# A change to a kernel

A Trainium2 kernel in Tile for eight cores. Each change is traced through the code before it is run; then its result is given, and at the end why.

## The inputs

From the reference program:

~~~python
kernel_name = 'mk_recurrent_d2_jaxref_r8_622134'
~~~

The reference program's inputs, by name, type and shape, before any split over the cores:

~~~text
L0_attn_x: bfloat16 [16, 256, 256]
L0_attn_nu_log: bfloat16 [32]
L0_attn_theta_log: bfloat16 [32]
L0_attn_B_re: bfloat16 [32, 256]
L0_attn_B_im: bfloat16 [32, 256]
L0_attn_C_re: bfloat16 [256, 32]
L0_attn_C_im: bfloat16 [256, 32]
L0_attn_D: bfloat16 [256]
L0_ffn_proj1: bfloat16 [1024, 256]
L0_ffn_proj1_bias: bfloat16 [1024]
L0_ffn_proj2: bfloat16 [256, 1024]
L0_ffn_proj2_bias: bfloat16 [256]
L0_ffn_gate_w: bfloat16 [256, 8]
L1_attn_Wq: bfloat16 [256, 3072]
L1_attn_Wkv_a: bfloat16 [256, 128]
L1_attn_kv_norm_w: bfloat16 [64]
L1_attn_Wkv_b: bfloat16 [64, 4096]
L1_attn_Wo: bfloat16 [2048, 256]
L1_ffn_base_w: bfloat16 [256, 256]
L1_ffn_base_b: bfloat16 [256]
L1_ffn_router_w: bfloat16 [8, 256]
L1_ffn_router_b: bfloat16 [8]
L1_ffn_lora_A: bfloat16 [8, 256, 16]
L1_ffn_lora_B: bfloat16 [8, 16, 256]
~~~

## The kernel

This version passes the check below.

~~~python
import ml_dtypes
import numpy as np
import concourse.bass as bass
import concourse.tile as tile
from concourse import mybir
from concourse.libnrt import PhysicalAddress
from concourse.replica_groups import get_dma_mask_from_physical, logical_to_physical_core_id
F32 = mybir.dt.float32
BF = mybir.dt.bfloat16
ACT = mybir.ActivationFunctionType
ALU = mybir.AluOpType
AX = mybir.AxisListType
MUL, ADD, SUB = ALU.mult, ALU.add, ALU.subtract
PI = float(np.pi)
SCALE = float(1.0 / np.sqrt(192.0))
MAGIC = 12582912.0
C1 = 6.28125
C2 = float(2 * np.pi - 6.28125)
CORES = ("core_a", "core_b", "hbm")
GROUP = [list(range(8))]
def input_shard_spec():
    return {
        "L0_attn_x": (CORES, None, None),
        "L1_attn_Wq": (None, CORES),
        "L1_attn_Wkv_b": (None, CORES),
        "L1_attn_Wo": (CORES, None),
    }
class _InOrder:
    def __init__(self, tc, engine):
        self.tc, self.engine, self.on = tc, engine, False
    def __getattr__(self, name):
        emit = getattr(self.engine, name)
        def call(*args, **kwargs):
            ins = emit(*args, **kwargs)
            if self.on:
                self.tc.keep_in_program_order(ins)
            return ins
        return call
def _consts():
    bf = ml_dtypes.bfloat16
    ident = np.eye(128, dtype=np.float32)
    src = np.array([0] * 32 + [1] * 32 + [0] * 32 + [1] * 32)
    dst = np.array([0] * 32 + [1] * 32 + [1] * 32 + [0] * 32)
    lane = np.arange(128) % 32
    dup = ((src[:, None] == dst[None, :]) & (lane[:, None] == lane[None, :])).astype(np.float32)
    one = np.zeros((128, 128), dtype=np.float32)
    one[0] = 1.0
    freqs = 1.0 / 10000.0 ** (np.arange(0, 64, 2, dtype=np.float32) / np.float32(64.0))
    t = np.arange(256, dtype=np.float32)
    ang = (t[:, None] * freqs[None, :].astype(np.float32)).astype(np.float64)
    cos, sin = np.cos(ang), np.sin(ang)
    cosT = np.concatenate([cos.T] * 4, axis=0)
    sinT = np.concatenate([sin.T, -sin.T] * 2, axis=0)
    first = np.concatenate([ident, dup, one], axis=1).astype(bf)
    trig = np.concatenate([cosT, sinT], axis=1).astype(bf)
    tok = np.stack([np.concatenate([cos, cos], 1), np.concatenate([sin, sin], 1)], axis=1)
    tok = tok.reshape(2, 128, 2, 64).transpose(1, 2, 0, 3).reshape(128, 256).astype(np.float32)
    return first, trig, tok
def kernel(tc, ins, outs):
    nc = tc.nc
    out = outs[0]
    first_np, trig_np, tok_np = _consts()
    first_d = nc.inline_tensor(first_np, name="cfirst")
    trig_d = nc.inline_tensor(trig_np, name="ctrig")
    tok_d = nc.inline_tensor(tok_np, name="ctok")
    V, S, G, T = (_InOrder(tc, e) for e in (nc.vector, nc.scalar, nc.gpsimd, nc.tensor))
    with (
        tc.tile_pool(name="w", bufs=1) as w,
        tc.tile_pool(name="wk", bufs=2) as wk,
        tc.tile_pool(name="ps", bufs=2, space=bass.MemoryType.PSUM) as ps,
    ):
        def sb(shape, dt, name):
            return w.tile(shape, dt, name=name)
        def pa(shape, dt=F32, name="pa"):
            return ps.tile(list(shape), dt, name=name, tag="a", bufs=4)
        def pS(shape, dt=F32, name="pS"):
            return ps.tile(list(shape), dt, name=name, tag="S", bufs=2)
        x = sb([128, 4, 256], BF, "x")
        xv = ins["L0_attn_x"][:].rearrange("b (t p) d -> p (b t) d", p=128)
        cb = sb([128, 384], BF, "cb")
        ident, dup, one = cb[:, 0:128], cb[:, 128:256], cb[:, 256:384]
        vec = sb([10, 128], BF, "vec")
        dummy = sb([128, 1], F32, "dummy")
        V.memset(dummy[:], 0.0)
        heat = sb([128, 512], BF, "heat")
        V.memset(heat[:], 0.0)
        ph = pS((128, 2, 512))
        def warm(n, pin=True):
            for i in range(n):
                ins = T.matmul(ph[:, i % 2, :], heat[:, 0:128], heat[:], start=True, stop=True)
                if pin:
                    tc.keep_in_program_order(ins)
        warm(7, False)
        vec2 = sb([2, 32], BF, "vec2")
        nc.sync.dma_start(x[:, 0:2], xv[:, 0:2])
        nc.scalar.dma_start(cb[:], first_d[:])
        nc.sync.dma_start(vec2[0:1, :], ins["L0_attn_theta_log"][:].unsqueeze(0))
        nc.scalar.dma_start(vec2[1:2, :], ins["L0_attn_nu_log"][:].unsqueeze(0))
        nc.sync.dma_start(x[:, 2:4], xv[:, 2:4])
        S.activation(dummy[:], dummy[:], ACT.Exp)
        p1 = sb([128, 8, 256], BF, "p1")
        nc.sync.dma_start(p1[:], ins["L0_ffn_proj1"][:].rearrange("(t p) e -> p t e", p=128))
        G.dma_start(vec[0:8, :], ins["L0_ffn_proj1_bias"][:].rearrange("(t p) -> t p", p=128))
        G.dma_start(vec[8:10, :], ins["L0_attn_D"][:].rearrange("(t p) -> t p", p=128))
        bb = sb([64, 256], BF, "bb")
        nc.scalar.dma_start(bb[0:32, :], ins["L0_attn_B_re"][:])
        nc.scalar.dma_start(bb[32:64, :], ins["L0_attn_B_im"][:])
        wqs = sb([128, 2, 384], BF, "wqs")
        nc.sync.dma_start(wqs[:], ins["L1_attn_Wq"][:].rearrange("(t p) e -> p t e", p=128))
        kvb = sb([64, 512], BF, "kvb")
        nc.sync.dma_start(kvb[:], ins["L1_attn_Wkv_b"][:])
        wos = sb([128, 2, 256], BF, "wos")
        nc.sync.dma_start(wos[:], ins["L1_attn_Wo"][:].rearrange("(h p) e -> p h e", p=128))
        p2 = sb([128, 2, 1024], BF, "p2")
        nc.sync.dma_start(p2[:], ins["L0_ffn_proj2"][:].rearrange("(t p) h -> p t h", p=128))
        cc = sb([128, 2, 64], BF, "cc")
        nc.sync.dma_start(cc[:, :, 0:32], ins["L0_attn_C_re"][:].rearrange("(t p) n -> p t n", p=128))
        nc.sync.dma_start(cc[:, :, 32:64], ins["L0_attn_C_im"][:].rearrange("(t p) n -> p t n", p=128))
        rows = sb([128, 520], BF, "rows")
        tt = sb([128, 256], F32, "tt")
        G.iota(tt[:], [[1, 256]], base=0, channel_multiplier=0, allow_small_or_imprecise_dtypes=True)
        G.memset(rows[:], 0.0)
        nc.sync.dma_start(rows[0:1, 0:256], ins["L0_ffn_proj2_bias"][:].unsqueeze(0))
        wkva = sb([128, 2, 128], BF, "wkva")
        nc.sync.dma_start(wkva[:], ins["L1_attn_Wkv_a"][:].rearrange("(t p) e -> p t e", p=128))
        tg = sb([128, 2, 256], BF, "tg")
        nc.sync.dma_start(tg[:].rearrange("p c t -> p (c t)"), trig_d[:])
        tok = sb([128, 2, 2, 64], F32, "tok")
        nc.sync.dma_start(tok[:].rearrange("p c t n -> p (c t n)"), tok_d[:])
        kvw = sb([128, 64], BF, "kvw")
        nc.sync.dma_start(kvw[:], ins["L1_attn_kv_norm_w"][:].partition_broadcast(128))
        bw = sb([128, 2, 256], BF, "bw")
        nc.sync.dma_start(bw[:], ins["L1_ffn_base_w"][:].rearrange("(t p) e -> p t e", p=128))
        rw = sb([8, 256], BF, "rw")
        nc.sync.dma_start(rw[:], ins["L1_ffn_router_w"][:])
        nc.sync.dma_start(rows[0:1, 256:512], ins["L1_ffn_base_b"][:].unsqueeze(0))
        nc.sync.dma_start(rows[0:1, 512:520], ins["L1_ffn_router_b"][:].unsqueeze(0))
        la = sb([128, 2, 8, 16], BF, "la")
        for k in range(2):
            nc.sync.dma_start(la[:, k], ins["L1_ffn_lora_A"][:, k * 128:(k + 1) * 128, :].rearrange("e p r -> p e r"))
        lb = sb([128, 256], BF, "lb")
        nc.sync.dma_start(lb[:], ins["L1_ffn_lora_B"][:].rearrange("e r d -> (e r) d"))
        nhalf = sb([128, 2], F32, "nhalf")
        V.memset(nhalf[:], -0.5)
        half = sb([128, 1], F32, "half")
        V.memset(half[:], 0.5)
        off = sb([128, 1], F32, "off")
        V.memset(off[0:64], 0.25)
        V.memset(off[64:128], 0.0)
        sgn = sb([128, 1], F32, "sgn")
        V.memset(sgn[0:96], 1.0)
        V.memset(sgn[96:128], -1.0)
        def transpose_batch(src, dst, nm):
            p = pa([128, 2, 256], BF, nm)
            for k in range(2):
                for i in range(2):
                    T.transpose(p[:, k, i * 128:(i + 1) * 128], src[:, i, k * 128:(k + 1) * 128], ident)
            V.tensor_copy(dst[:], p[:])
        xnT = [sb([128, 2, 256], BF, f"xnT{b}") for b in range(2)]
        p1T = sb([128, 2, 1024], BF, "p1T")
        vT = sb([128, 10], F32, "vT")
        tn = sb([128, 2], F32, "tn")
        vb = sb([128, 8], F32, "vb")
        sm = sb([128, 8], F32, "sm")
        rn = sb([128, 4], F32, "rn")
        trig1 = sb([128, 256], F32, "trig1")
        trig2 = sb([128, 256], F32, "trig2")
        trn = sb([128, 256], F32, "trn")
        rt = sb([128, 256], F32, "rt")
        bT = sb([128, 2, 128], BF, "bT")
        p2T = sb([128, 8, 256], BF, "p2T")
        ccx = sb([128, 2, 128], BF, "ccx")
        cT = sb([128, 256], BF, "cT")
        dD = sb([128, 2, 128], BF, "dD")
        pay = sb([128, 3, 256], BF, "pay")
        wt = sb([128, 8, 768], BF, "wt")
        wka = sb([128, 2, 128], BF, "wka")
        l0n = {}
        xns = [wk.tile([128, 2, 256], BF, name="xn") for b in range(2)]
        for b in range(2):
            l0n[b] = [wk.tile([128, 2, n], F32, name=nm) for nm, n in (("l0st", 6), ("l0mv", 2), ("l0rs", 1))]
        def l0_bn(b, i):
            V.bn_stats(l0n[b][0][:, i, :], x[:, 2 * b + i, :])
        def l0_aggr(b, i):
            V.bn_aggr(l0n[b][1][:, i, :], l0n[b][0][:, i, :])
        def l0_rstd(b):
            st, mv, rs = l0n[b]
            V.tensor_scalar(rs[:, :, 0], mv[:, :, 1], 1e-5, None, ADD)
            G.tensor_tensor(rs[:, :, 0], rs[:, :, 0], nhalf[:], ALU.pow)
        def l0_apply(b, i):
            st, mv, rs = l0n[b]
            V.tensor_scalar(xns[b][:, i, :], x[:, 2 * b + i, :], mv[:, i, 0:1], rs[:, i, 0:1], SUB, MUL)
        def l0_xt(b):
            transpose_batch(xns[b], xnT[b], "xnTp")
        def p1_transpose(k):
            p = pa((128, 1024), BF)
            for h in range(8):
                T.transpose(p[:, h * 128:(h + 1) * 128], p1[:, h, k * 128:(k + 1) * 128], ident)
            if k:
                V.tensor_copy(p1T[:, k, :], p[:])
            else:
                S.copy(p1T[:, k, :], p[:])
        def vec_columns():
            vp = pa((128, 10), BF)
            T.transpose(vp[:], vec[:], ident[0:10, 0:10])
            V.tensor_copy(vT[:], vp[:])
        def gelu_bias():
            V.scalar_tensor_tensor(vb[:], trig2[:, 0:8], 0.0, vT[:, 0:8], MUL, ADD)
        def phase_load():
            vr = sb([2, 4, 32], BF, "vr")
            V.tensor_copy(vr[:], vec2[:].unsqueeze(1).to_broadcast([2, 4, 32]))
            vp = pS((128, 2), BF)
            T.transpose(vp[:], vr[:].rearrange("p a n -> p (a n)"), ident[0:2, 0:2])
            V.tensor_copy(tn[:], vp[:])
            S.activation(sm[:, 3:4], tn[:, 0:1], ACT.Exp)
            S.activation(sm[:, 0:1], tn[:, 1:2], ACT.Exp)
        def phase_step(n):
            if n == 0:
                V.tensor_scalar(rn[:, 0:1], sm[:, 3:4], 1.0 / (2 * PI), None, MUL)
                V.tensor_scalar(sm[:, 1:2], sm[:, 0:1], 1.0, None, ADD)
                S.activation(sm[:, 2:3], sm[:, 1:2], ACT.Exp, scale=-1.0)
                S.activation(dummy[:], sm[:, 2:3], ACT.Sin)
            elif n == 1:
                V.tensor_scalar(rn[:, 1:2], rn[:, 0:1], MAGIC, MAGIC, ADD, SUB)
            elif n == 2:
                V.scalar_tensor_tensor(rn[:, 2:3], rn[:, 1:2], -C1, sm[:, 3:4], MUL, ADD)
            elif n == 3:
                V.scalar_tensor_tensor(rn[:, 3:4], rn[:, 1:2], -C2, rn[:, 2:3], MUL, ADD)
            elif n == 4:
                V.tensor_scalar(sm[:, 4:5], rn[:, 3:4], 1.0 / (2 * PI), None, MUL)
            elif n == 5:
                V.tensor_scalar(trig2[:], tt[:], sm[:, 4:5], off[:], MUL, ADD)
            elif n == 6:
                V.tensor_scalar(trn[:], trig2[:], MAGIC, MAGIC, ADD, SUB)
            else:
                V.tensor_tensor(trig2[:], trig2[:], trn[:], SUB)
                S.activation(trig2[:], trig2[:], ACT.Sin, scale=6.283185)
                S.activation(dummy[:], trig2[:, 0:1], ACT.Gelu)
        def decay_small():
            V.tensor_tensor(sm[:, 5:6], sm[:, 2:3], sm[:, 2:3], MUL)
            V.tensor_scalar(sm[:, 5:6], sm[:, 5:6], -1.0, 1.0, MUL, ADD)
            V.tensor_scalar(sm[:, 5:6], sm[:, 5:6], 0.0, None, ALU.max)
            G.tensor_tensor(sm[:, 5:6], sm[:, 5:6], half[:], ALU.pow)
            G.tensor_scalar(rt[:], tt[:], 0.0, sm[:, 2:3], MUL, ADD)
        def decay_big():
            V.tensor_tensor(sm[:, 6:7], sm[:, 5:6], sgn[:], MUL)
            V.tensor_scalar(trig1[:], trig2[:], sm[:, 6:7], None, MUL)
        def b_transpose():
            p = pa((128, 2, 64), BF)
            for k in range(2):
                T.transpose(p[:, k, :], bb[:, k * 128:(k + 1) * 128], ident[0:64, 0:64])
            V.tensor_copy(bT[:, :, 0:64], p[:])
            V.tensor_copy(bT[:, :, 64:96], p[:, :, 32:64])
            V.tensor_copy(bT[:, :, 96:128], p[:, :, 0:32])
        def p2_transpose(e):
            p = pa((128, 8, 128), BF)
            for h in range(8):
                T.transpose(p[:, h, :], p2[:, e, h * 128:(h + 1) * 128], ident)
            V.tensor_copy(p2T[:, :, e * 128:(e + 1) * 128], p[:])
        def c_transpose():
            G.tensor_copy(ccx[:, :, 0:32], cc[:, :, 0:32])
            G.tensor_scalar(ccx[:, :, 32:64], cc[:, :, 32:64], -1.0, None, MUL)
            G.tensor_scalar(ccx[:, :, 64:96], cc[:, :, 0:32], -1.0, None, MUL)
            G.tensor_scalar(ccx[:, :, 96:128], cc[:, :, 32:64], -1.0, None, MUL)
            p = pa((128, 256), BF)
            for k in range(2):
                T.transpose(p[:, k * 128:(k + 1) * 128], ccx[:, k, :], ident)
            V.tensor_scalar(cT[:], p[:], 0.5, None, MUL)
            for k in range(2):
                G.tensor_scalar(dD[:, k, :], ident, vT[:, 8 + k:9 + k], 0.5, MUL, MUL)
        fold = sb([128, 768], BF, "fold")
        def fold_weights():
            for k in range(2):
                G.tensor_copy(pay[:, 1, k * 128:(k + 1) * 128].rearrange("p (h j i) -> p h j i", h=2, j=2),
                              wqs[:, k, :].rearrange("p (h x) -> p h x", h=2)[:, :, 128:192].rearrange("p h (i j) -> p h j i", j=2))
            p = pa((128, 768), BF)
            for hh in range(2):
                for k in range(2):
                    T.transpose(p[:, hh * 256 + k * 128:hh * 256 + (k + 1) * 128], wqs[:, k, hh * 192:hh * 192 + 128], ident)
            for j in range(4):
                T.transpose(p[:, 512 + j * 64:576 + j * 64], kvb[:, j * 128:(j + 1) * 128], ident[0:64, 0:64])
            V.tensor_copy(fold[:], p[:])
        def fold_send():
            p = pa((128, 2, 256))
            for k in range(2):
                for hh in range(2):
                    T.matmul(p[:, 0, k * 128 + hh * 64:k * 128 + hh * 64 + 64], fold[:, hh * 256 + k * 128:hh * 256 + (k + 1) * 128],
                             fold[:, 512 + 2 * hh * 64:576 + 2 * hh * 64], start=True, stop=True)
            for hh in range(2):
                T.matmul(p[hh * 64:hh * 64 + 64, 1, :], fold[:, 576 + 2 * hh * 64:640 + 2 * hh * 64], wos[:, hh, :], start=True, stop=True)
            l0n["pay"] = p
        def pay_send():
            V.tensor_copy(pay[:, 0:3:2, :], l0n["pay"][:])
            with tc.collective(replica_groups=GROUP, shared_outs=[wt[:]], sems=1) as cx0:
                inc = cx0.remote_dma_broadcast_einops(wt[:], pay[:].rearrange("p a c -> p (a c)"), remote_sem=cx0.sems[0], repeat="R p f -> S p R f")
                cx0.wait_inc(cx0.sems[0], inc, acquire=[wt[:]])
        def l1_wka():
            G.tensor_scalar(kvw8[:], kvw[:], 8.0, None, MUL)
            G.tensor_copy(wka[:, :, 0:64], wkva[:, :, 0:64])
            G.tensor_copy(wka[:, :, 64:128].rearrange("p k (j i) -> p k j i", j=2), wkva[:, :, 64:128].rearrange("p k (i j) -> p k j i", j=2))
        def half_silu(fs):
            ts = [wk.tile([128, 256], F32, name="glt", bufs=4) for f in fs]
            us = [wk.tile([128, 256], F32, name="glu", bufs=6) for f in fs]
            for t, f in zip(ts, fs):
                S.activation(t[:], f, ACT.Tanh, scale=0.5)
            for t, u, f in zip(ts, us, fs):
                V.scalar_tensor_tensor(u[:], t[:], 1.0, f, ADD, MUL)
            return us
        x1 = sb([128, 4, 256], F32, "x1")
        every = [[sb([128, 8, 512], BF, "every0")], [sb([128, 8, 256], BF, f"every1{n}") for n in range(2)]]
        hTs, vvs, xmT, xlT, pps, xms = {}, {}, {}, {}, {}, {}
        def l0_hidden(b, h2):
            if h2 == 0:
                hTs[b] = wk.tile([128, 8, 256], BF, name="hT")
            hT = hTs[b]
            p = pa((128, 2, 256))
            for j in range(2):
                h = 2 * h2 + j
                for k in range(2):
                    T.matmul(p[:, j, :], p1T[:, k, h * 128:(h + 1) * 128], xnT[b][:, k, :], start=k == 0, stop=k == 1)
            for j in range(2):
                h = 2 * h2 + j
                S.activation(hT[:, h, :], p[:, j, :], ACT.Gelu, bias=vb[:, h:h + 1])
        def l0_scan(b):
            pu = pS((128, 2, 512))
            for k in range(2):
                T.matmul(pu[:, 0, 0:256], bT[:, k, :], xnT[b][:, k, :], start=k == 0, stop=k == 1)
            uu = wk.tile([128, 256], BF, name="uu")
            V.tensor_tensor(uu[:], pu[:, 0, 0:256], trig1[:], MUL)
            pps[b] = (pu, uu)
        def l0_scan2(b):
            pu, uu = pps[b]
            T.matmul(pu[:, 1, 0:256], dup, uu[:], start=True, stop=True)
            gg = wk.tile([128, 256], F32, name="gg")
            V.tensor_tensor_scan(gg[:], rt[:], pu[:, 1, 0:256], 0.0, MUL, ADD)
            vv = wk.tile([128, 256], BF, name="vv")
            l0n["gg", b] = gg
            vvs[b] = vv
        def l0_scan3(b):
            V.tensor_tensor(vvs[b][:], l0n["gg", b][:], trig2[:], MUL)
        def l0_out(b, j):
            pps[b, j] = pa((128, 512))
            pp, hT, vv = pps[b, j], hTs[b], vvs[b]
            ts = slice(j * 128, (j + 1) * 128)
            f = pp[:, 0:256]
            y = pp[:, 256:512]
            T.matmul(f, one, rows[:, 0:256], start=True, stop=False)
            for h in range(8):
                T.matmul(f, hT[:, h, ts], p2T[:, h, :], start=False, stop=h == 7)
            T.matmul(y, vv[:, ts], cT[:], start=True, stop=False)
            for k in range(2):
                T.matmul(y[:, k * 128:(k + 1) * 128], xnT[b][:, k, ts], dD[:, k, :], start=False, stop=k == 1)
        def l0_tail(b):
            xms[b] = [wk.tile([128, 2, 256], BF, name="xm"), wk.tile([128, 2, 256], F32, name="xf"), wk.tile([128, 2, 256], BF, name="xl"),
                      wk.tile([128, 2, 6], F32, name="l1st"), wk.tile([128, 2, 2], F32, name="l1mv"), wk.tile([128, 2, 2], F32, name="l1rs"),
                      [wk.tile([128, 256], F32, name="glu", bufs=6) for j in range(2)]]
        def tail_step(b, *steps):
            xm, xf, xl, st, mv, rs, us = xms[b]
            for n, j in steps:
                i = 2 * b + j
                u, f, y = us[j], pps[b, j][:, 0:256], pps[b, j][:, 256:512]
                if n == 9:
                    l0n["t", j] = wk.tile([128, 256], F32, name="glt", bufs=4)
                    S.activation(l0n["t", j][:], f, ACT.Tanh, scale=0.5)
                elif n == 0:
                    t = l0n["t", j]
                    V.scalar_tensor_tensor(u[:], t[:], 1.0, f, ADD, MUL)
                elif n == 1:
                    V.tensor_tensor(u[:], u[:], y, MUL)
                elif n == 2:
                    V.tensor_tensor(x1[:, i, :], u[:], x[:, i, :], ADD)
                elif n == 3:
                    V.bn_stats(st[:, j, :], x1[:, i, :])
                elif n == 4:
                    V.bn_aggr(mv[:, j, :], st[:, j, :])
                elif n == 5:
                    V.tensor_scalar(rs[:, j, 0:1], mv[:, j, 1:2], 1e-5, None, ADD)
                    G.tensor_tensor(rs[:, j, 0:1], rs[:, j, 0:1], nhalf[:, 0:1], ALU.pow)
                elif n == 6:
                    V.tensor_scalar(xm[:, j, :], x1[:, i, :], mv[:, j, 0:1], rs[:, j, 0:1], SUB, MUL)
                elif n == 7:
                    V.tensor_scalar(rs[:, :, 0], mv[:, :, 1], 1e-5, None, ADD)
                    G.tensor_tensor(rs[:, :, 0], rs[:, :, 0], nhalf[:], ALU.pow)
                else:
                    V.scalar_tensor_tensor(rs[:, j, 1:2], mv[:, j, 0:1], -1.0, rs[:, j, 0:1], MUL, MUL)
        def l0_xl(b):
            xm, xf, xl, st, mv, rs, us = xms[b]
            for j in range(2):
                i = 2 * b + j
                if b:
                    V.tensor_scalar(xf[:, j, :], x1[:, i, :], rs[:, j, 0:1], rs[:, j, 1:2], MUL, ADD)
                else:
                    S.activation(xf[:, j, :], x1[:, i, :], ACT.Identity, bias=rs[:, j, 1:2], scale=rs[:, j, 0:1])
                G.tensor_tensor(xl[:, j, :], xf[:, j, :], xm[:, j, :], SUB)
            xlT[b] = xl
        def l0_xmt(b):
            xmT[b] = sb([128, 2, 256], BF, f"xmT{b}")
            transpose_batch(xms[b][0], xmT[b], "xmTp")
        def l1_weights():
            p = pa((128, 2, 264), BF)
            for k in range(2):
                for o in range(2):
                    T.transpose(p[:, k, o * 128:(o + 1) * 128], bw[:, o, k * 128:(k + 1) * 128], ident)
                T.transpose(p[:, k, 256:264], rw[:, k * 128:(k + 1) * 128], ident[0:8, 0:8])
            V.tensor_copy(bwT[:], p[:])
        bwT = sb([128, 2, 264], BF, "bwT")
        res = sb([128, 4, 256], BF, "res")
        c1 = sb([128, 4, 65], BF, "c1")
        V.memset(c1[:, :, 64:65], 1.0)
        ctxT = [sb([128, 8, 256], BF, f"ctxT{b}") for b in range(2)]
        rcs = sb([128, 2, 2, 16], F32, "rcs")
        kvw8 = sb([128, 64], BF, "kvw8")
        onec = sb([128, 1], BF, "onec")
        V.memset(onec[:], 1.0)
        mid = sb([128, 512], BF, "mid")
        kTs, kcs = {}, {}
        def l1_kv(b):
            xT = xmT[b]
            pk = pS((128, 2, 128)) if b == 0 else pa((128, 2, 128))
            for i in range(2):
                for k in range(2):
                    T.matmul(pk[:, i, :], xT[:, k, i * 128:(i + 1) * 128], wka[:, k, :], start=k == 0, stop=k == 1)
            sq = wk.tile([128, 64], F32, name="sq")
            ss = wk.tile([128, 2], F32, name="ss")
            for i in range(2):
                S.activation(sq[:], pk[:, i, 0:64], ACT.Square, accum_out=ss[:, i:i + 1])
            G.tensor_scalar(ss[:], ss[:], 64.0 * 1.1920928955078125e-07, None, ADD)
            G.tensor_tensor(ss[:], ss[:], nhalf[:], ALU.pow)
            kcs[b] = (pk, ss, wk.tile([128, 2, 160], BF, name="kr"))
        def l1_kr(b):
            pk, ss, kr = kcs[b]
            m1 = wk.tile([128, 2, 64], F32, name="m1")
            m2 = wk.tile([128, 2, 64], F32, name="m2")
            V.tensor_tensor(m1[:], pk[:, :, 64:128], tok[:, 0], MUL)
            V.tensor_tensor(m2[:], pk[:, :, 64:128], tok[:, 1], MUL)
            lo, hi = slice(0, 32), slice(32, 64)
            def rep(a, n):
                return a.unsqueeze(2).to_broadcast([128, 2, n, 32])
            G.tensor_tensor(kr[:].rearrange("p i (n c) -> p i n c", c=32)[:, :, 0:5:2], rep(m1[:, :, lo], 3), rep(m2[:, :, hi], 3), SUB)
            G.tensor_tensor(kr[:].rearrange("p i (n c) -> p i n c", c=32)[:, :, 1:4:2], rep(m1[:, :, hi], 2), rep(m2[:, :, lo], 2), ADD)
        def l1_c(b):
            pk, ss, kr = kcs[b]
            for i in range(2):
                V.scalar_tensor_tensor(c1[:, 2 * b + i, 0:64], pk[:, i, 0:64], ss[:, i:i + 1], kvw8[:], MUL, MUL)
        def l1_kt(b):
            kr = kcs[b][2]
            pkT = pa((128, 2, 256), BF)
            kT = wk.tile([128, 3, 256], BF, name="kT")
            for s in range(2):
                for i in range(2):
                    T.transpose(pkT[:, s, i * 128:(i + 1) * 128], kr[:, i, s * 32:s * 32 + 128], ident)
            (V.tensor_copy if b else S.copy)(kT[:, 1:3], pkT[:])
            pcT = pa((128, 256), BF)
            for i in range(2):
                c = c1[:, 2 * b + i, 0:64]
                for e in range(2):
                    T.transpose(pcT[e * 64:e * 64 + 64, i * 128:(i + 1) * 128], c, ident)
            S.copy(kT[:, 0], pcT[:])
            kTs[b] = kT
        qs, Ps, cxs = {}, {}, {}
        def l1_q(b, hf, g2, t2=None, late=False):
            xT = xmT[b]
            if g2 == 0:
                qs[b, hf] = wk.tile([128, 3, 4, 256], BF, name="q", bufs=3)
            q = qs[b, hf]
            pr = pa((128, 2, 256))
            for j in range(2):
                r = hf * 4 + g2 * 2 + j
                for k in range(2):
                    T.matmul(pr[:, j, :], wt[:, r, 256 + k * 128:384 + k * 128], xT[:, k, :], start=k == 0, stop=k == 1)
            pq = pa((128, 2, 256))
            for j in range(2):
                r = hf * 4 + g2 * 2 + j
                for k in range(2):
                    T.matmul(pq[:, j, :], wt[:, r, k * 128:128 + k * 128], xT[:, k, :], start=k == 0, stop=k == 1)
            gs = slice(g2 * 2, g2 * 2 + 2)
            rS = wk.tile([128, 2, 256], BF, name="rS", bufs=4)
            S.copy(rS[:], pr[:])
            if late or g2:
                S.copy(q[:, 0, gs, :], pq[:])
            else:
                V.tensor_copy(q[:, 0, gs, :], pq[:])
            def rope():
                (t2 or G).tensor_tensor(q[:, 2, gs, :], rS[:], tg[:, 1].unsqueeze(1).to_broadcast([128, 2, 256]), MUL)
                V.tensor_tensor(q[:, 1, gs, :], rS[:], tg[:, 0].unsqueeze(1).to_broadcast([128, 2, 256]), MUL)
            if late:
                return rope
            rope()
        def pexp(pt):
            P = wk.tile([128, 2, 512], BF, name="P", tag="P", bufs=8)
            S.activation(P[:], pt[:], ACT.Exp, scale=SCALE)
            return P
        def l1_s(b, hf, g2, late=False):
            q, kT = qs[b, hf], kTs[b]
            st = pS((128, 2, 512))
            na = 2 if g2 < 2 else 4
            for s in range(3):
                for e in range(2):
                    es = slice(e * 64, e * 64 + 64)
                    if g2 < 2:
                        T.matmul(st[:, e, :], kT[es, s, 0:128], q[es, s, 2 * g2:2 * g2 + 2, :].rearrange("p a t -> p (a t)"), start=s == 0, stop=s == 2)
                    else:
                        T.matmul(st[:, e, :].rearrange("p (a t) -> p a t", a=4), kT[es, s, 128:256], q[es, s, :, 128:256], start=s == 0, stop=s == 2)
            def rest():
                P = pexp(st)
                d = P[:].rearrange("p e (a t) -> p e a t", a=na)[:, :, :, 0:128]
                G.affine_select(d, d, [[0, 2], [0, na], [1, 128]], ALU.is_ge, 0.0, base=0, channel_multiplier=-1)
                Ps[b, hf, g2] = P
            if late:
                return rest
            rest()
        def l1_ctx(b, hf, qt):
            if (hf, qt) == (0, 0):
                cxs[b] = wk.tile([128, 2, 16, 64], BF, name="cx")
            cx = cxs[b]
            for g2 in range(2):
                P = Ps[b, hf, g2][:].rearrange("p e (a t) -> p e a t", a=2)
                P1v = Ps[b, hf, 2][:].rearrange("p e (a t) -> p e a t", a=4)
                po = pa((128, 4, 65))
                for j in range(2):
                    for e in range(2):
                        o = po[:, 2 * j + e, :]
                        T.matmul(o, P[:, e, j, qt * 128:(qt + 1) * 128], c1[:, 2 * b, :], start=True, stop=qt == 0)
                        if qt:
                            T.matmul(o, P1v[:, e, 2 * g2 + j, :], c1[:, 2 * b + 1, :], start=False, stop=True)
                h0 = hf * 8 + g2 * 4
                rc = rcs[:, b, qt, h0:h0 + 4].unsqueeze(2)
                V.reciprocal(rc, po[:, :, 64:65])
                V.tensor_tensor(cx[:, qt, h0:h0 + 4, :], po[:, :, 0:64], rc.to_broadcast([128, 4, 64]), MUL)
        def l1_ct(b, hf, qt):
            cx = cxs[b]
            pt = pa((128, 4, 128), BF)
            for j in range(4):
                T.transpose(pt[:, j, :], cx[:, qt, hf * 8 + 2 * j:hf * 8 + 2 * j + 2, :].rearrange("p h c -> p (h c)"), ident)
            (S.copy if b and (hf, qt) != (1, 1) else V.tensor_copy)(ctxT[b][:, hf * 4:hf * 4 + 4, qt * 128:(qt + 1) * 128], pt[:])
        gts, uus = {}, {}
        def l1_gates(b):
            xlt = wk.tile([128, 2, 256], BF, name="xlt")
            transpose_batch(xlT[b], xlt, "xlTp")
            gts[b] = xlt
        def l1_gates2(b):
            xT, xlt = xmT[b], gts[b]
            plog = pa((128, 2, 8))
            for i in range(2):
                ts = slice(i * 128, (i + 1) * 128)
                T.matmul(plog[:, i, :], one, rows[:, 512:520], start=True, stop=False)
                for k in range(2):
                    T.matmul(plog[:, i, :], xT[:, k, ts], bwT[:, k, 256:264], start=False, stop=False)
                    T.matmul(plog[:, i, :], xlt[:, k, ts], bwT[:, k, 256:264], start=False, stop=k == 1)
            lg = wk.tile([128, 2, 8], F32, name="lg")
            V.tensor_copy(lg[:], plog[:])
            t8 = wk.tile([128, 2, 8], F32, name="t8")
            sel = wk.tile([128, 2, 8], F32, name="sel")
            ex = wk.tile([128, 2, 8], F32, name="ex")
            for i in range(2):
                V.max(t8[:, i, :], lg[:, i, :])
            V.tensor_tensor(ex[:], lg[:], t8[:, :, 0:1].to_broadcast([128, 2, 8]), SUB)
            S.activation(ex[:], ex[:], ACT.Exp)
            V.memset(t8[:, :, 2:8], -3.0e38)
            for i in range(2):
                V.match_replace(sel[:, i, :], t8[:, i, :], lg[:, i, :], 3.0e38)
            V.tensor_scalar(sel[:], sel[:], 3.0e38, None, ALU.is_equal)
            V.tensor_tensor(ex[:], ex[:], sel[:], MUL)
            gs = wk.tile([128, 2], F32, name="gs")
            V.tensor_reduce(gs[:], ex[:], AX.X, ADD)
            V.reciprocal(gs[:], gs[:])
            gate = wk.tile([128, 2, 8, 16], BF, name="gate")
            for i in range(2):
                V.tensor_scalar(gate[:, i], ex[:, i, :].unsqueeze(2).to_broadcast([128, 8, 16]), gs[:, i:i + 1], 2.0, MUL, MUL)
            gts[b] = gate
        def l1_gates3(b):
            xT, gate = xmT[b], gts[b]
            pgx = pa((128, 2, 256))
            for i in range(2):
                T.matmul(pgx[:, 0, i * 128:(i + 1) * 128], gate[:, i].rearrange("p e r -> p (e r)"), ident, start=True, stop=True)
            for k in range(2):
                T.matmul(pgx[:, 1, :], la[:, k].rearrange("p e r -> p (e r)"), xT[:, k, :], start=k == 0, stop=k == 1)
            gx = wk.tile([128, 256], F32, name="gx")
            S.copy(gx[:], pgx[:, 0, :])
            V.tensor_tensor(mid[:, b * 256:(b + 1) * 256], pgx[:, 1, :], gx[:], MUL)
        def l1_gate_path(b):
            pf = pa((128, 2, 256))
            for j in range(2):
                f = pf[:, j, :]
                ts = slice((2 * b + j) * 128, (2 * b + j + 1) * 128)
                T.matmul(f, one, rows[:, 256:512], start=True, stop=False)
                for k in range(2):
                    T.matmul(f, xmT[b][:, k, j * 128:(j + 1) * 128], bwT[:, k, 0:256], start=False, stop=False)
                T.matmul(f, mid[:, ts], lb[:], start=False, stop=True)
            uus[b] = half_silu([pf[:, j, :] for j in range(2)])
        def l1_z(b, j, lo, hi):
            for h in range(lo, hi):
                T.matmul(pzs[b, j][:], ctxT[b][:, h, j * 128:(j + 1) * 128], wt[:, h, 512:768], start=h == 0, stop=h == 7)
        def l1_res(b, j):
            i = 2 * b + j
            v = wk.tile([128, 256], F32, name="glv", bufs=2)
            V.scalar_tensor_tensor(v[:], uus[b][j][:], 0.5, pzs[b, j][:], MUL, MUL)
            V.tensor_tensor(res[:, i, :], v[:], x1[:, i, :], ADD)
        def l1_finish(b, j, alloc=pa):
            pzs[b, j] = alloc((128, 256))
            l1_z(b, j, 0, 8)
            l1_res(b, j)
        pzs = {}
        ov = out[:].rearrange("(r b) (t p) d -> b r t p d", b=2, p=128)
        def routes(arm):
            chip = arm.logical - arm.logical % 8
            phys = [logical_to_physical_core_id(chip + r, arm.node_id_4, trn_type="TRN2") for r in range(8)]
            masks = [get_dma_mask_from_physical(p, phys[0]) for p in phys]
            return PhysicalAddress.from_phys(phys[0], node_id=arm.node_id_4), masks
        def send(cx, parts):
            for arm in tc.SwitchCoreId([mybir.EngineType.Pool, mybir.EngineType.SP], n=512):
                root, masks = routes(arm)
                r = arm.logical % 8
                for sem, dst, b, lo, hi in parts:
                    cx.remote_dma(dst[:, r], res[:, 2 * b + lo:2 * b + hi].rearrange("p t d -> p (t d)"), remote_sem=cx.sems[sem],
                                  pid=root.pnc, routing_id=root.rid, dma_engine_mask=masks[r])
                if r == 0:
                    for sem, dst, b, lo, hi in parts:
                        cx.wait_inc(cx.sems[sem], sum(m.bit_count() for m in masks), acquire=[dst[:]])
                    for sem, dst, b, lo, hi in parts:
                        store(dst, b, lo, hi)
        def store(src, b, lo, hi):
            for t in range(lo, hi):
                for rh in range(2):
                    nc.sync.dma_start(ov[b, rh * 4:rh * 4 + 4, t].rearrange("r p d -> p r d"),
                                      src[:, rh * 4:rh * 4 + 4, (t - lo) * 256:(t - lo + 1) * 256])
        def unsafe_sums(src):
            mn = wk.tile([128, 2], F32, name="mn")
            ok = wk.tile([128, 2], BF, name="ok")
            V.tensor_reduce(mn[:, 0:1], src, AX.X, ALU.min)
            V.tensor_reduce(mn[:, 1:2], src, AX.X, ALU.max)
            V.tensor_scalar(mn[:, 0:1], mn[:, 0:1], 1e-30, None, ALU.is_gt)
            V.scalar_tensor_tensor(ok[:, 0:1], mn[:, 1:2], 1e20, mn[:, 0:1], ALU.is_lt, MUL)
            return ok
        def unsafe_flag(ok):
            pf = pa((1, 1))
            T.matmul(pf[:], ok[:, 0:1], onec[:], start=True, stop=True)
            flag = wk.tile([1, 1], mybir.dt.int32, name="flag")
            V.tensor_scalar(flag[:], pf[:], 128.0, None, ALU.is_lt)
            return flag
        def load_flag(flag):
            loads, vals = nc.values_load_multi_w_load_instructions(
                flag[:], min_val=0, max_val=1, skip_runtime_bounds_check_because="a comparison wrote 0 or 1")
            for ld in loads:
                tc.keep_in_program_order(ld)
            return vals[0]
        def safe_attention(b):
            kT, xT = kTs[b], xmT[b]
            with tc.For_i(0, 8, 1) as r:
                rr = bass.ds(r, 1)
                p = pS((128, 2, 256))
                for k in range(2):
                    T.matmul(p[:, 0, :], wt[:, rr, 256 + k * 128:384 + k * 128].rearrange("p a c -> p (a c)"), xT[:, k, :], start=k == 0, stop=k == 1)
                for k in range(2):
                    T.matmul(p[:, 1, :], wt[:, rr, k * 128:128 + k * 128].rearrange("p a c -> p (a c)"), xT[:, k, :], start=k == 0, stop=k == 1)
                rS = wk.tile([128, 256], BF, name="rSs", bufs=1)
                q = wk.tile([128, 3, 256], BF, name="qsafe", bufs=1)
                V.tensor_copy(rS[:], p[:, 0, :])
                V.tensor_copy(q[:, 0, :], p[:, 1, :])
                for s in range(2):
                    V.tensor_tensor(q[:, 1 + s, :], rS[:], tg[:, s], MUL)
                cx = wk.tile([128, 2, 2, 64], BF, name="cxs", bufs=1)
                for qt in range(2):
                    nk = 128 * (qt + 1)
                    for e in range(2):
                        es = slice(e * 64, e * 64 + 64)
                        p = pS((128, 256))
                        for s in range(3):
                            T.matmul(p[:, 0:nk], q[es, s, qt * 128:(qt + 1) * 128], kT[es, s, 0:nk], start=s == 0, stop=s == 2)
                        sc = wk.tile([128, 256], F32, name="sc", bufs=1)
                        V.tensor_copy(sc[:, 0:nk], p[:, 0:nk])
                        dg = sc[:, nk - 128:nk]
                        G.affine_select(dg, dg, [[-1, 128]], ALU.is_ge, -3.0e38, base=0, channel_multiplier=1)
                        mx = wk.tile([128, 1], F32, name="mx", bufs=1)
                        V.tensor_reduce(mx[:], sc[:, 0:nk], AX.X, ALU.max)
                        V.tensor_scalar(sc[:, 0:nk], sc[:, 0:nk], mx[:], None, SUB)
                        P = wk.tile([128, 256], BF, name="Ps", bufs=1)
                        S.activation(P[:, 0:nk], sc[:, 0:nk], ACT.Exp, scale=SCALE)
                        pt = pS((128, 256), BF)
                        for kb in range(qt + 1):
                            T.transpose(pt[:, kb * 128:(kb + 1) * 128], P[:, kb * 128:(kb + 1) * 128], ident)
                        PT = wk.tile([128, 256], BF, name="PT", bufs=1)
                        V.tensor_copy(PT[:, 0:nk], pt[:, 0:nk])
                        po = pS((128, 65))
                        for kb in range(qt + 1):
                            T.matmul(po[:], PT[:, kb * 128:(kb + 1) * 128], c1[:, 2 * b + kb, :], start=kb == 0, stop=kb == qt)
                        V.reciprocal(mx[:], po[:, 64:65])
                        V.tensor_scalar(cx[:, qt, e, :], po[:, 0:64], mx[:], None, MUL)
                    pt = pS((128, 128), BF)
                    T.transpose(pt[:], cx[:, qt].rearrange("p e c -> p (e c)"), ident)
                    V.tensor_copy(ctxT[b][:, rr, qt * 128:(qt + 1) * 128], pt[:].unsqueeze(1))
            for j in range(2):
                l1_finish(b, j, pS)
        def guarded(bad, b):
            with tc.If(load_flag(bad)):
                state = T.on, G.on, S.on, V.on
                T.on = G.on = S.on = V.on = False
                safe_attention(b)
                T.on, G.on, S.on, V.on = state
        V.on = G.on = True
        l0_bn(0, 0)
        l0_bn(0, 1)
        l0_aggr(0, 0)
        l0_aggr(0, 1)
        l0_rstd(0)
        phase_load()
        warm(3)
        l0_bn(1, 0)
        phase_step(0)
        l0_bn(1, 1)
        phase_step(1)
        l0_apply(0, 0)
        phase_step(2)
        l0_apply(0, 1)
        phase_step(3)
        l0_aggr(1, 0)
        phase_step(4)
        l0_aggr(1, 1)
        phase_step(5)
        l0_rstd(1)
        phase_step(6)
        l0_xt(0)
        phase_step(7)
        p1_transpose(0)
        p1_transpose(1)
        vec_columns()
        gelu_bias()
        l0_apply(1, 0)
        l0_apply(1, 1)
        l0_hidden(0, 0)
        b_transpose()
        decay_small()
        l0_hidden(0, 1)
        fold_weights()
        l0_xt(1)
        decay_big()
        l0_scan(0)
        l0_hidden(0, 2)
        p2_transpose(0)
        l0_scan2(0)
        l0_hidden(0, 3)
        p2_transpose(1)
        l0_scan3(0)
        T.on = True
        l0_hidden(1, 0)
        c_transpose()
        fold_send()
        pay_send()
        l0_scan(1)
        l0_out(0, 0)
        l0_scan2(1)
        l0_hidden(1, 1)
        l0_tail(0)
        tail_step(0, (9, 0), (0, 0), (1, 0))
        l0_scan3(1)
        l0_out(0, 1)
        tail_step(0, (2, 0))
        l0_hidden(1, 2)
        l0_hidden(1, 3)
        tail_step(0, (9, 1), (0, 1), (3, 0), (1, 1), (4, 0), (2, 1), (5, 0), (3, 1), (4, 1), (5, 1), (6, 0), (6, 1), (8, 0), (8, 1))
        l1_wka()
        l0_out(1, 0)
        l0_out(1, 1)
        l0_tail(1)
        S.on = True
        tail_step(1, (9, 0))
        S.activation(dummy[:], l0n["t", 0][:, 0:1], ACT.Exp)
        tail_step(1, (9, 1), (0, 0))
        l0_xmt(0)
        l0_xl(0)
        tail_step(1, (1, 0), (0, 1), (2, 0))
        l1_kv(0)
        tail_step(1, (1, 1))
        l1_kr(0)
        rope = [l1_q(0, 0, 0, t2=V, late=True)]
        tail_step(1, (3, 0), (2, 1))
        l1_c(0)
        tail_step(1, (4, 0), (3, 1))
        rope.append(l1_q(0, 0, 1, late=True))
        rope[0]()
        tail_step(1, (4, 1), (7, 0))
        rope[1]()
        rope.append(l1_q(0, 1, 0, late=True))
        tail_step(1, (6, 0), (6, 1), (8, 0), (8, 1))
        l1_kt(0)
        rope.append(l1_q(0, 1, 1, t2=V, late=True))
        rope[2]()
        l1_s(0, 0, 0)
        l0_xmt(1)
        rope[3]()
        rest = l1_s(0, 0, 1, late=True)
        l1_kv(1)
        l1_kr(1)
        rest()
        l1_c(1)
        l1_s(0, 0, 2)
        l1_q(1, 0, 0, t2=V)
        l1_s(0, 1, 0)
        V.on = False
        l1_weights()
        l1_q(1, 0, 1)
        l1_s(0, 1, 1)
        l1_ctx(0, 0, 0)
        l1_s(0, 1, 2)
        l1_ctx(0, 0, 1)
        l1_kt(1)
        l1_q(1, 1, 0)
        l1_gates(0)
        l1_s(1, 0, 0)
        l1_gates2(0)
        l1_ct(0, 0, 0)
        l0_xl(1)
        l1_ct(0, 0, 1)
        l1_q(1, 1, 1)
        l1_s(1, 0, 1)
        l1_ctx(0, 1, 0)
        l1_ctx(0, 1, 1)
        l1_gates3(0)
        l1_gates(1)
        l1_s(1, 0, 2)
        with tc.collective(replica_groups=GROUP, shared_outs=[e[:] for b in range(2) for e in every[b]], sems=3) as cx1:
            l1_ct(0, 1, 0)
            l1_ct(0, 1, 1)
            l1_gate_path(0)
            ok = unsafe_sums(rcs[:, 0].rearrange("p q h -> p (q h)"))
            l1_gates2(1)
            l1_s(1, 1, 2)
            bad = unsafe_flag(ok)
            l1_finish(0, 0)
            l1_ctx(1, 0, 0)
            l1_s(1, 1, 0)
            l1_s(1, 1, 1)
            l1_finish(0, 1)
            guarded(bad, 0)
            send(cx1, [(0, every[0][0], 0, 0, 2)])
            l1_ctx(1, 0, 1)
            l1_gates3(1)
            l1_ctx(1, 1, 0)
            l1_ct(1, 0, 0)
            l1_ctx(1, 1, 1)
            l1_ct(1, 0, 1)
            l1_gate_path(1)
            for j in range(2):
                pzs[1, j] = pS((128, 256))
                l1_z(1, j, 0, 4)
            V.on = True
            l1_ct(1, 1, 0)
            l1_ct(1, 1, 1)
            ok = unsafe_sums(rcs[:, 1].rearrange("p q h -> p (q h)"))
            l1_z(1, 0, 4, 8)
            l1_res(1, 0)
            bad = unsafe_flag(ok)
            l1_z(1, 1, 4, 8)
            l1_res(1, 1)
            guarded(bad, 1)
            send(cx1, [(1 + n, every[1][n], 1, n, n + 1) for n in range(2)])
~~~

## The check

Each version is built for the chip and then run in the instruction-level simulator with its race detector on. The run must end, and the outputs must be finite and agree with the reference within bounds. A version can fail by a data race, a semaphore race, a deadlock, NaN or inf, wrong values, a read of memory that it has not written, or a refusal by the build. The simulator fills memory that was never written with NaN and refuses most reads of bytes that still belong to an earlier tile. Tile gives a tile its slot at its first write; tiles of one tag take their slots in the order in which the code first writes them, while other ready work may be reordered; a deadlock over slots is found when the kernel is built. The race detector takes semaphore waits and drains, with what follows from them, as order. Queue order serves between TensorE's matmuls and transposes, except in the row-tile case below; on another engine it does not order a compute instruction's write after an earlier compute instruction's read, whatever the distance. It also counts as data races, when nothing orders them, two engines on one PSUM bank and 32-partition quadrant, reads included; two matmuls from different row tiles of one tiling mode into one bank and quadrant; and two Pool instructions in which different Q7 cores both read or both write the same 16 partitions, the cores being counted from each operand's start partition. A wait on an engine's compute instruction covers its earlier compute instructions. Most reads of SBUF or PSUM bytes last written under another tensor's name are refused, padding included.

## Change 1, to the kernel above

~~~diff
--- before.py
+++ after.py
@@ -527,9 +527,9 @@
                 rc = rcs[:, b, qt, h0:h0 + 4].unsqueeze(2)
                 V.reciprocal(rc, po[:, :, 64:65])
                 V.tensor_tensor(cx[:, qt, h0:h0 + 4, :], po[:, :, 0:64], rc.to_broadcast([128, 4, 64]), MUL)
-        def l1_ct(b, hf, qt):
+        def l1_ct(b, hf, qt, alloc=pa):
             cx = cxs[b]
-            pt = pa((128, 4, 128), BF)
+            pt = alloc((128, 4, 128), BF)
             for j in range(4):
                 T.transpose(pt[:, j, :], cx[:, qt, hf * 8 + 2 * j:hf * 8 + 2 * j + 2, :].rearrange("p h c -> p (h c)"), ident)
             (S.copy if b and (hf, qt) != (1, 1) else V.tensor_copy)(ctxT[b][:, hf * 4:hf * 4 + 4, qt * 128:(qt + 1) * 128], pt[:])
@@ -625,18 +625,19 @@
                     nc.sync.dma_start(ov[b, rh * 4:rh * 4 + 4, t].rearrange("r p d -> p r d"),
                                       src[:, rh * 4:rh * 4 + 4, (t - lo) * 256:(t - lo + 1) * 256])
         def unsafe_sums(src):
-            mn = wk.tile([128, 2], F32, name="mn")
-            ok = wk.tile([128, 2], BF, name="ok")
-            V.tensor_reduce(mn[:, 0:1], src, AX.X, ALU.min)
-            V.tensor_reduce(mn[:, 1:2], src, AX.X, ALU.max)
-            V.tensor_scalar(mn[:, 0:1], mn[:, 0:1], 1e-30, None, ALU.is_gt)
-            V.scalar_tensor_tensor(ok[:, 0:1], mn[:, 1:2], 1e20, mn[:, 0:1], ALU.is_lt, MUL)
+            hi = wk.tile([128, 32], F32, name="hi")
+            ok = wk.tile([128, 32], BF, name="ok")
+            G.tensor_scalar(hi[:], src, 1e20, None, ALU.is_lt)
+            G.tensor_scalar(ok[:], src, 1e-30, None, ALU.is_gt)
+            G.tensor_tensor(ok[:], ok[:], hi[:], MUL)
             return ok
         def unsafe_flag(ok):
-            pf = pa((1, 1))
-            T.matmul(pf[:], ok[:, 0:1], onec[:], start=True, stop=True)
+            pf = pa((1, 32))
+            T.matmul(pf[:], onec[:], ok[:], start=True, stop=True)
+            n = wk.tile([1, 1], F32, name="nok")
             flag = wk.tile([1, 1], mybir.dt.int32, name="flag")
-            V.tensor_scalar(flag[:], pf[:], 128.0, None, ALU.is_lt)
+            V.tensor_reduce(n[:], pf[:], AX.X, ADD)
+            V.tensor_scalar(flag[:], n[:], 4096.0, None, ALU.is_lt)
             return flag
         def load_flag(flag):
             loads, vals = nc.values_load_multi_w_load_instructions(
@@ -659,7 +660,7 @@
                 V.tensor_copy(q[:, 0, :], p[:, 1, :])
                 for s in range(2):
                     V.tensor_tensor(q[:, 1 + s, :], rS[:], tg[:, s], MUL)
-                cx = wk.tile([128, 2, 2, 64], BF, name="cxs", bufs=1)
+                cx = cxs[b][:].rearrange("p q (r e) c -> p q r e c", e=2)
                 for qt in range(2):
                     nk = 128 * (qt + 1)
                     for e in range(2):
@@ -685,12 +686,15 @@
                         for kb in range(qt + 1):
                             T.matmul(po[:], PT[:, kb * 128:(kb + 1) * 128], c1[:, 2 * b + kb, :], start=kb == 0, stop=kb == qt)
                         V.reciprocal(mx[:], po[:, 64:65])
-                        V.tensor_scalar(cx[:, qt, e, :], po[:, 0:64], mx[:], None, MUL)
-                    pt = pS((128, 128), BF)
-                    T.transpose(pt[:], cx[:, qt].rearrange("p e c -> p (e c)"), ident)
-                    V.tensor_copy(ctxT[b][:, rr, qt * 128:(qt + 1) * 128], pt[:].unsqueeze(1))
+                        V.tensor_scalar(cx[:, qt, rr, e, :].rearrange("p a c -> p (a c)"), po[:, 0:64], mx[:], None, MUL)
+            for hf in range(2 - b):
+                for qt in range(2):
+                    l1_ct(b, hf, qt, pS)
             for j in range(2):
-                l1_finish(b, j, pS)
+                if b:
+                    l1_z(b, j, 0, 4)
+                else:
+                    l1_finish(b, j, pS)
         def guarded(bad, b):
             with tc.If(load_flag(bad)):
                 state = T.on, G.on, S.on, V.on
@@ -838,19 +842,18 @@
             l1_ctx(1, 1, 0)
             l1_ct(1, 0, 0)
             l1_ctx(1, 1, 1)
+            ok = unsafe_sums(rcs[:, 1].rearrange("p q h -> p (q h)"))
             l1_ct(1, 0, 1)
             l1_gate_path(1)
+            bad = unsafe_flag(ok)
             for j in range(2):
                 pzs[1, j] = pS((128, 256))
                 l1_z(1, j, 0, 4)
+            guarded(bad, 1)
             V.on = True
             l1_ct(1, 1, 0)
             l1_ct(1, 1, 1)
-            ok = unsafe_sums(rcs[:, 1].rearrange("p q h -> p (q h)"))
-            l1_z(1, 0, 4, 8)
-            l1_res(1, 0)
-            bad = unsafe_flag(ok)
-            l1_z(1, 1, 4, 8)
-            l1_res(1, 1)
-            guarded(bad, 1)
-            send(cx1, [(1 + n, every[1][n], 1, n, n + 1) for n in range(2)])
+            for j in range(2):
+                l1_z(1, j, 4, 8)
+                l1_res(1, j)
+                send(cx1, [(1 + j, every[1][j], 1, j, j + 1)])
~~~

### Trace

1. The diff, hunk by hunk.
 - `l1_ct` gains `alloc=pa`, so its PSUM tile may come from tag "a" (4 slots) or, with `pS`, from tag "S" (2 slots).
 - `unsafe_sums` becomes three Pool instructions over [128, 32], with tiles "hi" (F32) and "ok" (BF). The DVE min and max reductions go.
 - `unsafe_flag` swaps operands: `onec` is stationary, `ok` is moving, and the output is (1, 32). A reduction into "nok" follows, compared with 4096.
 - `safe_attention` writes into `cxs[b]` through a rearranged view instead of tile "cxs". The per-r transpose and the copy into `ctxT` leave the loop.
 - After that loop come `l1_ct(b, hf, qt, pS)` for `hf in range(2 - b)`, then `l1_z(b, j, 0, 4)` for b=1 or `l1_finish` for b=0.
 - In the schedule, the sums, the flag and `guarded(bad, 1)` move ahead of `l1_ct(1, 1, *)`. `guarded` now sits between the first and second halves of `l1_z(1, j, ...)`. One `send` per j replaces the joint send.

2. Operands of the new sums. `src` is `rcs[:, b]` viewed as "p (q h)": 2*16 = 32 fp32 columns in SBUF. `hi` is [128, 32] F32 and `ok` is [128, 32] BF, both in SBUF, so Pool touches no PSUM, which the Trainium skill forbids to it. All three instructions start at partition 0, so each Q7 core stays on its own 16 partitions. The chain hi, ok, ok*hi carries dependencies that Tile tracks. A NaN in `src` compares to 0 and so counts as unsafe. This closes.

3. The flag. `T.matmul(pf[:], onec[:], ok[:], ...)` has a stationary operand of [128, 1] and a moving operand of [128, 32], giving [1, 32]. Both are bf16, and `onec` is set by `V.memset(onec[:], 1.0)`. Each column sums to at most 128, and 32*128 = 4096, so `is_lt 4096.0` is 0 exactly when all values are safe. `n` is fp32, is written by the reduction from PSUM, and is read afterwards. The constant agrees.

4. Is every `rcs[:, 1]` entry written before the moved sums? The reciprocals come from `l1_ctx(1, 0, 0)`, `l1_ctx(1, 0, 1)`, `l1_ctx(1, 1, 0)` and `l1_ctx(1, 1, 1)`. The sums are placed after the last of these, so all 2*16 columns have a writer.

5. The view `cxs[b][:].rearrange("p q (r e) c -> p q r e c", e=2)` has shape [128, 2, 8, 2, 64]. Index `[:, qt, rr, e, :]` gives [128, 1, 64], merged to [128, 64], matching `po[:, 0:64]`. Head index 2r+e is checked against `l1_ct`, which takes heads `hf*8+2*j` and the next one into ctxT row hf*4+j. For r = 0, 3 and 7 the heads are 0/1, 6/7 and 14/15, and the rows are 0, 3 and 7. They agree. `cxs[b]` is first written by `l1_ctx(b, 0, 0)`, before either If.

6. What the b=1 repair covers. `range(2 - 1)` redoes hf=0 for both qt inside the If, and `l1_ct(1, 1, 0)` and `l1_ct(1, 1, 1)` afterwards read the repaired cx for hf=1. `l1_z(1, j, 0, 4)` restarts with `start=h == 0` on rows 0..3. The later `l1_z(1, j, 4, 8)` adds rows 4..7, and `stop=h == 7` ends the group. Arithmetically this is sound, provided `pzs[1, j]` stays live across the If.

7. That proviso raises a question: which PSUM slots do the tiles inside the If take while `pzs[1, j]` lives? The lines before the guard are:
 `pzs[1, j] = pS((128, 256))`, `l1_z(1, j, 0, 4)`, for j = 0 and 1, then `guarded(bad, 1)`.
 `pS` is `ps.tile(..., tag="S", bufs=2)`. Its largest tile is (128, 2, 512) fp32, 4 KiB per partition, or two banks per slot. Two slots take four banks, and tag "a" with 4 slots of one bank takes the other four, so all eight are used and tag "S" has no third slot.

8. Slots by hand at that point. The score tiles of `l1_s(1, 1, 0)` and `l1_s(1, 1, 1)` are released by their exponentials. The S tiles in `guarded(bad, 0)` were last used inside that If. `pzs[1, 0]` then takes one S slot at its first matmul with h=0, and `pzs[1, 1]` takes the other. Both slots are held.

9. The next S tile in code order is in `safe_attention(1)`, first trip: `p = pS((128, 2, 256))`, first written by the matmul `p[:, 0, :]`. It needs a release of `pzs[1, 0]` or `pzs[1, 1]`. A tile's release depends on all its accessors. For `pzs[1, 0]` these include `l1_z(b, j, 0, 4)` at the end of the same If, then `l1_z(1, 0, 4, 8)` and the read in `l1_res(1, 0)` after the If. For `pzs[1, 1]` they are the same with j=1. None can precede the matmul that asks for the slot.

10. Can reordering escape this? An If is scheduled as one discrete unit, so `l1_res(1, j)` cannot move inside it; nor can it move ahead of it, because it reads `pzs[1, j]`, which `l1_z(b, j, 0, 4)` inside the If writes. `l1_z(1, j, 4, 8)` also reads ctxT rows written by `l1_ct(1, 1, *)` from cx, which the If writes, so the data dependency also points past the block. Nor can the If's tile be first written before pzs, because tiles of one tag are first written in code order. That `bad` is 0 at run time does not help, because slots are assigned when the kernel is built. The cycle is closed: the first S tile of the If waits for `pzs`, and `pzs` waits for code behind the If.

11. Comparison with the old order. There, `guarded(bad, 1)` followed `l1_res(1, 0)` and `l1_res(1, 1)`, so both old pzs tiles were finished, and the branch made fresh ones through `l1_finish(b, j, pS)`. The new order keeps the accumulators open across the block, which is the difference that matters.

12. The b=0 guard for the same fault. `pzs[0, j]` came from `pa` through `l1_finish(0, 0)` and `l1_finish(0, 1)`, and both are consumed before `guarded(bad, 0)`. Inside, the S tiles of the loop, of four `l1_ct(0, hf, qt, pS)` calls and of two `l1_finish` calls each end at their own copy, at the `V.tensor_scalar` into cx or at `l1_res`. Two slots suffice, so this place closes.

13. The split sends. Parts use `cx.sems[1 + j]` and `every[1][j]`, with lo, hi = j, j+1, so the semaphores and destinations are the same as before and distinct from sems[0]. `res` column 2+j is written by `l1_res(1, j)` just ahead of its send. No conflict appears.

14. Weighing. Steps 2 to 6, 12 and 13 show no fault. Steps 7 to 10 give a slot cycle on tag "S" that holds on every schedule and is met when the kernel is built, before any simulated access. The forecast is a deadlock found by the build, at the first `pS` tile of `safe_attention(1)`.

Verdict before the run: it deadlocks (chance of passing: 3 in 100).

### Result

The version deadlocked.

~~~text
concourse.bass_interp.DeadlockException: Deadlock detected!
Tile pS_2286 (needed by I-2274, BassTileLoopBlock from kernel.py::650) is waiting for a slot of tag 'S' of pool 'ps' (bufs=2); all of that tag's slots are held by pS_2256, pS_2261.
If the tiles on a line above must be live at the same time, raise bufs= for their tag or give some of them another tag.
Core 0 deadlocked waiting for tile slot pS_2286 (space=PSUM, bytes=524288, tag=Some("S_ps_101")) in instruction I-2274
Core 0, ins I-2390, InstMatmult from kernel.py::34 deadlocked waiting for instruction I-2318, InstTensorScalarPtr from kernel.py::34 to complete in instruction I-2390
Core 0, ins I-2390, InstMatmult from kernel.py::34 deadlocked waiting for instruction I-2340, InstTensorScalarPtr from kernel.py::34 to complete in instruction I-2390
Core 0, ins
~~~

## Trying a fix

Step 9 found it: pS_2256 and pS_2261 are the two accumulators `pzs[1, j]`, and pS_2286, needed by loop block I-2274, is the first S tile of `safe_attention(1)`. One repair is to free tag "S" across the If; tag "a" is unused there. The message is cut.

~~~diff
--- before.py
+++ after.py
@@ -848,5 +848,5 @@
             bad = unsafe_flag(ok)
             for j in range(2):
-                pzs[1, j] = pS((128, 256))
+                pzs[1, j] = pa((128, 256))
                 l1_z(1, j, 0, 4)
             guarded(bad, 1)
~~~

The branch then finds both S slots free, since every earlier score tile ends at its exponential. Tag "a" has 4 one-bank slots: the two accumulators hold two, and the branch takes none. `l1_ct(1, 1, 0)` and `l1_ct(1, 1, 1)` take the other two, freed by the readers of the gate and flag tiles. PSUM stays at eight banks. The remaining risk is a second fault in the branch or in the split sends, which this build never reached. Chance of passing: 83 in 100.

The patched version passed the check.

The pass confirms that the build now orders the If and that the split sends stand; the printed result does not show whether the branch was taken, and the patched version was not run on a chip. The patch cures the fault for the check and keeps all of the change. It gives up two of tag "a"'s four slots from the first `l1_z` half until each `l1_res`. No printed line shows another place to mend.

## Why change 1 failed

A tag has only its `bufs` slots, and a tile still needed after a block keeps its slot throughout it. The message and the code show this; that an If is scheduled as one unit is how Tile orders code, and the message does not state it. In the original order both `l1_res` calls preceded the guard, so the accumulators were finished before the branch asked for a tile.

On a chip. The build stops while the instructions are being ordered, so no program exists and nothing reaches a chip.

The trace in hindsight. Steps 7 to 10 decided it and hold, and step 11 correctly named the lost protection. The patched version keeps the new sums, flag, rearranged `cx` view and split sends, so its pass agrees with steps 2 to 4 and 13 in the simulator and shows that the view of step 5 builds; no printed line tests what step 2 says of a NaN. The values that the branch writes, in steps 5 and 6, are tested only if the branch is taken, and nothing printed shows that it was. Step 12's claim for b=0 agrees too, since that branch still uses `pS` and builds. The trace named no second fault, and the run met none.

To carry over. When a block comes to stand between two uses of a tile and the later use cannot move ahead of it, as here between the parts of an open PSUM accumulation, add the slots of its tag that such tiles hold to those that the block itself needs at one time for other tiles: a sum above `bufs` deadlocks the build, whether or not the branch is taken at run time.
